# A change to a kernel

A Trainium2 kernel in raw Bass. Each change is traced through the code before it is run; then its result is given, and at the end why.

## The inputs

The reference program's inputs, by name, type and shape:

~~~text
L0_attn_x: float32 [1, 4096, 256]
L0_attn_ln1_g: float32 [256]
L0_attn_ln1_b: float32 [256]
L0_attn_Wqkv: float32 [256, 768]
L0_attn_bqkv: float32 [768]
L0_attn_Wo: float32 [256, 256]
L0_attn_bo: float32 [256]
L0_attn_ln2_g: float32 [256]
L0_attn_ln2_b: float32 [256]
L0_attn_W1: float32 [256, 1024]
L0_attn_b1: float32 [1024]
L0_attn_W2: float32 [1024, 256]
L0_attn_b2: float32 [256]
L0_ffn_rw: float32 [8, 256]
L0_ffn_rb: float32 [8]
L0_ffn_w1: float32 [8, 256, 1024]
L0_ffn_b1: float32 [8, 1024]
L0_ffn_w2: float32 [8, 1024, 256]
L0_ffn_b2: float32 [8, 256]
L0_ffn_sw1: float32 [256, 1024]
L0_ffn_sb1: float32 [1024]
L0_ffn_sw2: float32 [1024, 256]
L0_ffn_sb2: float32 [256]
~~~

## The kernel

This version passes the check below. Parts that the changes do not touch are left out, as marked.

~~~python
import numpy as np
import concourse.bass as bass
from concourse import mybir
from contextlib import ExitStack
F32, BF16, I32 = mybir.dt.float32, mybir.dt.bfloat16, mybir.dt.int32
F32R = mybir.dt.float32r
ACT, ALU, AX = mybir.ActivationFunctionType, mybir.AluOpType, mybir.AxisListType
P = 128
N, D = 4096, 256
H, HD = 16, 16
F, E = 1024, 8
NT = N // P
CH = 512
NC = N // CH
TPC = CH // P
EPS = 1e-5
def root_steps(nc, dve, made, out, var, root, t):
    sem, n = made
    steps = (lambda: nc.vector.reciprocal(out, root),
# ... lines 20 to 23 left out
    for step in steps:
# ... lines 25 to 28 left out
def product(nc, out, lhs, rhs, pick_l, pick_r, n, ready=None):
    terms = [(b, l, r) for b in range(n) for l, r in ((0, 0), (0, 1), (1, 0))]
    for at, (b, l, r) in enumerate(terms):
        if ready and (l, r) == (0, 0):
            ready(b)
        mm = nc.tensor.matmul(out, pick_l(lhs[l], b), pick_r(rhs[r], b), start=(at == 0), stop=(at == len(terms) - 1))
    return mm
def project_tokens(nc, io, scratch, keep):
    x, wqkv, rwT = io["x"], io["wqkv"], io["rwT"]
    with ExitStack() as ctx:
        sb = lambda name, shape, dt=F32: ctx.enter_context(nc.sbuf_tensor("proj_" + name, shape, dt))
        sem = lambda name: ctx.enter_context(nc.semaphore("proj_" + name))
        X = XN = keep["XN"]
        XNs = sb("XNs", [P, TPC, D])
        XNN = sb("XNN", [P, TPC, D])
        XT = sb("XT", [P, 2, CH])
# ... lines 45 to 47 left out
        RW = sb("RW", [P, 2, E])
# ... lines 49 to 55 left out
        QS = sb("QS", [P, 2, 2 * D])
        QR = sb("QR", [P, TPC, 2 * D])
# ... lines 58 to 68 left out
        WRAW = [flat(buf)[:, 0:3 * D] for buf in (QS, YS)]
# ... lines 70 to 85 left out
        ps = ctx.enter_context(nc.psum_tensor("psA", [P, 8, CH], F32))
        TB, QKB, VB, QTB = 0, 2, 4, 6
# ... lines 88 to 99 left out
        consts, first_part = sem("consts"), sem("first_part")
        x_in = [sem(f"x_in{c}") for c in range(NC // 2)]
        xv = x.rearrange("o (t p) d -> p (o t) d", p=P)
        with nc.Block() as block:
            @block.sync
            def _(sp):
                for c in range(NC):
                    sp.dma_start(X[:, TPC * c:TPC * (c + 1), :], xv[:, TPC * c:TPC * (c + 1), :]).then_inc(x_in[c // 2], 16)
                for dst, src in ((WRAW[0], wqkv[0:P, :]),
# ... lines 109 to 112 left out
                                 (BQ[:, :], io["bqkv"].rearrange("(a n) -> a n", a=1).broadcast_to([P, 3 * D])),
                                 (RB[:, :], io["rb"].rearrange("(a n) -> a n", a=1).broadcast_to([P, E])),
# ... lines 115 to 117 left out
                                 (SB2[:, :], io["sb2"].rearrange("(a n) -> a n", a=1).broadcast_to([P, D]))):
# ... lines 119 to 121 left out
                for buf, half in ((QB, 0), (QC, 1)):
                    sp.dma_start(buf[:, :, :].rearrange("p a b -> p (a b)").rearrange("p (f d) -> p f d", d=D),
                                 io["sw2"].rearrange("(h f p) d -> h p f d", p=P, h=2)[half, :, :, :]).then_inc(s2_in, 16)
                with sp.Fori(0, NC) as c:
# ... lines 126 to 138 left out
                sp.wait_ge(y_out, 16 * (NC + 1))
                for half in range(2):
                    sp.wait_ge(v_out[half], 16 * (NT // 2 + 1))
                for u in range(4):
                    sp.wait_ge(p_out[u], 16 * (NC + 1))
            @block.gpsimd
            def _(pool):
                nc.gpsimd.memset(ident[:, :], 0.0).then_inc(consts, 1)
                nc.gpsimd.memset(VA[:, :, :, :], 0.0).then_inc(consts, 1)
                pool.wait_ge(consts, 2)
                nc.gpsimd.affine_select(out=ident[:, :], in_=ident[:, :], compare_op=ALU.not_equal, fill=1.0,
                                        base=0, pattern=[[-1, P]], channel_multiplier=1).then_inc(va_ok, 1)
# ... lines 151 to 155 left out
                with pool.Fori(0, NC) as c:
                    for j in range(TPC):
                        pool.wait_ge(qk_biased, TPC * c + j + 1)
                        pool.wait_ge(rotated, TPC * c + j + 1)
                        nc.gpsimd.tensor_tensor(
                            QC[:, j % 2, :].rearrange("p (h d) -> p h d", d=HD),
                            QB[:, j % 2, :].rearrange("p (h d) -> p h d", d=HD),
                            COS[:, bass.ds(TPC * c + j, 1), :].broadcast_to([P, 2 * H, HD]), ALU.mult).then_inc(cosed, 1)
            @block.vector
            def _(dve):
# ... lines 166 to 172 left out
                for c in range(NC):
                    dve.wait_ge(x_in[c // 2], 32)
                    for t in range(TPC * c, TPC * (c + 1)):
                        nc.vector.bn_stats(ST[:, t, :], X[:, t, :]).then_inc(stats, 1)
# ... lines 177 to 183 left out
                for t in range(NT):
                    nc.vector.tensor_scalar(XN[:, t, :], X[:, t, :], MV[:, t, 0:1], R1[:, t:t + 1],
# ... lines 186 to 200 left out
                def rotate(c, j):
                    dve.wait_ge(cosed, TPC * c + j + 1)
                    dve.wait_ge(sined, 2 * (TPC * c + j + 1))
                    nc.vector.tensor_tensor(QR[:, j, :], QC[:, j % 2, :], QS[:, j % 2, :], ALU.add).then_inc(rotated, 1)
# ... lines 205 to 215 left out
                with dve.Fori(0, NC) as c:
                    for j in range(TPC):
# ... lines 218 to 232 left out
                        qs = QS[:, j % 2, :].rearrange("p (h d) -> p h d", d=HD)
                        for lo, hi in ((0, HD // 2), (HD // 2, 0)):
                            nc.vector.tensor_tensor(qs[:, :, lo:lo + HD // 2], qb[:, :, hi:hi + HD // 2],
                                                    SIN[:, bass.ds(TPC * c + j, 1), lo:lo + HD // 2].broadcast_to([P, 2 * H, HD // 2]),
# ... lines 237 to 255 left out
            def _(act):
# ... lines 257 to 286 left out
                with act.Fori(0, NC) as c:
                    stage_first((c + 1) % NC * TPC)
                    stage_second((c + 1) % NC * TPC)
# ... lines 290 to 300 left out
            def _(pe):
                def transposes(c, hidden):
                    for v, (src, need) in enumerate(((XNs, 1), (XNN, 5))):
                        pe.wait_ge(chunk_in, 5 * c + need)
                        for k in range(2):
                            if hidden is not None:
                                pe.wait_ge(h_act, hidden - 3 + 2 * v + k)
                            for j in range(TPC):
                                mm = nc.tensor.transpose(ps[:, TB + 2 * v + k, j * P:(j + 1) * P], src[:, j, k * P:(k + 1) * P], ident[:, :])
                            mm.then_inc(xposed, 1)
# ... lines 311 to 315 left out
                with pe.Fori(0, NC) as c:
                    pe.wait_ge(xt_ready, 4 * c + 4)
                    pe.wait_ge(nx_lo, 2 * (c + 1))
                    for j in range(TPC):
                        tok = slice(j * P, (j + 1) * P)
# ... lines 321 to 330 left out
                        for k in range(2):
                            mm = nc.tensor.matmul(ps[:, VB + j % 2, D:D + E], XT[:, k, tok], RW[:, k, :], start=(k == 0), stop=(k == 1))
                        mm.then_inc(v_ps, 1)
# ... lines 334 to 343 left out
                    for j in range(TPC):
                        pe.wait_ge(low_made, 4 * c + j + 1)
                        for i in range(TPC):
                            if j == 0:
                                pe.wait_ge(rotated, TPC * c + i + 3)
                            mm = nc.tensor.transpose(ps[:, QTB + j % 2, i * P:(i + 1) * P], QR[:, i, j * P:(j + 1) * P], ident[:, :])
                        mm.then_inc(qt_ps, 1)
# ... lines 351 to 357 left out
def routing(nc, ctx, scratch, keep, ps):
    CAP = N // E
    sb = lambda name, shape, dt=F32: ctx.enter_context(nc.sbuf_tensor("route_" + name, shape, dt))
    sem = lambda name: ctx.enter_context(nc.semaphore("route_" + name))
# ... lines 362 to 376 left out
    R = [sb(f"R{i}", [P, NT]) for i in range(2)]
# ... lines 378 to 384 left out
    consts, cum, link, ohb, slots, sent = sem("r_consts"), sem("r_cum"), sem("r_link"), sem("r_ohb"), sem("r_slots"), sem("r_sent")
    zeroed, zeroed_row = sem("r_zeroed"), sem("r_zeroed_row")
    over_t = lambda ap: ap.rearrange("p (a e) -> p a e", a=1).broadcast_to([P, NT, E])
    over_e = lambda ap: ap.rearrange("p (t a) -> p t a", a=1).broadcast_to([P, NT, E])
# ... lines 389 to 392 left out
    def constants(pool):
        nc.gpsimd.memset(tri[:, :], 1.0).then_inc(consts, 1)
        nc.gpsimd.memset(ones[:, :], 1.0).then_inc(consts, 1)
        nc.gpsimd.memset(ZR[:, :], 0.0).then_inc(zeroed_row, 1)
        pool.wait_ge(consts, 2)
        nc.gpsimd.affine_select(out=tri[:, :], in_=tri[:, :], compare_op=ALU.is_gt, fill=0.0, base=0,
                                pattern=[[1, P]], channel_multiplier=-1).then_inc(consts, 1)
        nc.gpsimd.iota(TOKI[:, :], pattern=[[P, NT]], base=0, channel_multiplier=1).then_inc(consts, 1)
# ... lines 401 to 405 left out
                                         in_=keep["XN"][:, t, :], in_offset=None).then_inc(sent, 16)
        pool.wait_ge(sent, 16 * NT)
    def count(pe):
        for i in range(2):
            pe.wait_ge(ohb, i + 1)
            pe.wait_ge(consts, 4)
            rhs = OHB[:, i, :, :].rearrange("p t e -> p (t e)")
            nc.tensor.matmul(ps[:, 2 * i, 0:NT * E], tri[:, :], rhs, start=True, stop=True).then_inc(cum, 1)
            nc.tensor.matmul(ps[:, 2 * i + 1, 0:NT * E], ones[:, :], rhs, start=True, stop=True).then_inc(cum, 1)
    def choose(dve):
        v = nc.vector
        made = [0]
        def link_up(ins):
            made[0] += 1
            ins.then_inc(link, 1)
            dve.wait_ge(link, made[0])
        def first_of(logits, i):
            link_up(v.tensor_reduce(M[:, :], logits[:, :, :], AX.X, ALU.max))
            link_up(v.tensor_tensor(A[:, :, :], logits[:, :, :], over_e(M[:, :]), ALU.is_equal))
            link_up(v.tensor_tensor(A[:, :, :], A[:, :, :], over_t(W8[:, :]), ALU.mult))
            link_up(v.tensor_reduce(R[i][:, :], A[:, :, :], AX.X, ALU.max))
            link_up(v.tensor_tensor(OH[i][:, :, :], A[:, :, :], over_e(R[i][:, :]), ALU.is_equal))
        def places(i, out):
            psv = lambda b: ps[:, b, 0:NT * E].rearrange("p (t e) -> p t e", e=E)
            dve.wait_ge(cum, 2 * (i + 1))
            link_up(v.tensor_copy(B[:, :, :], psv(2 * i + 1)))
            for e in range(E):
                link_up(v.tensor_tensor_scan(INC[:, :, e], ONE[:, :], B[:, :, e], 0.0, ALU.mult, ALU.add))
            link_up(v.tensor_tensor(B[:, :, :], INC[:, :, :], B[:, :, :], ALU.subtract))
            link_up(v.tensor_tensor(POS[:, :, :], psv(2 * i), B[:, :, :], ALU.add))
        for e in range(E):
            link_up(v.memset(W8[:, e:e + 1], float(E - e)))
        link_up(v.memset(ONE[:, :], 1.0))
        first_of(LG, 0)
        v.tensor_copy(OHB[:, 0, :, :], OH[0][:, :, :]).then_inc(ohb, 1)
        link_up(v.scalar_tensor_tensor(B[:, :, :], OH[0][:, :, :], BIG, LG[:, :, :], ALU.mult, ALU.add))
        first_of(B, 1)
        places(0, POS)
        link_up(v.tensor_tensor(A[:, :, :], OH[0][:, :, :], POS[:, :, :], ALU.mult))
        link_up(v.tensor_reduce(PT1[:, :], A[:, :, :], AX.X, ALU.add))
        link_up(v.tensor_scalar(KEPT[:, :], PT1[:, :], float(CAP), None, ALU.is_lt))
        link_up(v.tensor_scalar(USED[:, :], INC[:, NT - 1, :], float(CAP), None, ALU.min))
        link_up(v.tensor_scalar(OVF[:, :], KEPT[:, :], -1.0, 1.0, ALU.mult, ALU.add))
        v.tensor_tensor(OHB[:, 1, :, :], OH[1][:, :, :], over_e(OVF[:, :]), ALU.mult).then_inc(ohb, 1)
        places(1, POS)
        link_up(v.tensor_tensor(A[:, :, :], POS[:, :, :], over_t(USED[:, :]), ALU.add))
        link_up(v.tensor_tensor(A[:, :, :], A[:, :, :], OH[1][:, :, :], ALU.mult))
        link_up(v.tensor_reduce(PT2[:, :], A[:, :, :], AX.X, ALU.add))
        link_up(v.tensor_scalar(T2[:, :], PT2[:, :], float(CAP), None, ALU.is_lt))
        link_up(v.tensor_tensor(T2[:, :], T2[:, :], OVF[:, :], ALU.mult))
        link_up(v.tensor_tensor(FB[:, :], OVF[:, :], T2[:, :], ALU.subtract))
        for r, pos, gate, out in ((R[0], PT1, KEPT, S1), (R[1], PT2, T2, S2)):
            link_up(v.tensor_scalar(out[:, :], r[:, :], -float(CAP), float(N), ALU.mult, ALU.add))
            link_up(v.tensor_tensor(out[:, :], out[:, :], pos[:, :], ALU.add))
            link_up(v.tensor_tensor(out[:, :], out[:, :], gate[:, :], ALU.mult))
        dve.wait_ge(consts, 4)
        link_up(v.tensor_copy(TOK[:, :], TOKI[:, :]))
        link_up(v.tensor_scalar(TOK[:, :], TOK[:, :], float(N), None, ALU.add))
        link_up(v.tensor_tensor(TOK[:, :], TOK[:, :], FB[:, :], ALU.mult))
        link_up(v.tensor_tensor(S1[:, :], S1[:, :], S2[:, :], ALU.add))
        link_up(v.tensor_tensor(S1[:, :], S1[:, :], TOK[:, :], ALU.add))
        link_up(v.tensor_copy(SLOT[:, :], S1[:, :]))
        link_up(v.tensor_scalar(S1[:, :], S1[:, :], float(N - 1), None, ALU.min))
        link_up(v.tensor_copy(TAKE[:, :], S1[:, :]))
        link_up(v.tensor_scalar(KEPT[:, :], FB[:, :], -1.0, 1.0, ALU.mult, ALU.add))
        dve.sem_inc(slots, 1)
    return zero_places, constants, send_rows, count, choose, zeroed_row, ZR
HG = 4
NG = H // HG
TILE = P // 2
MROW, MROWS = 32, 4
TERMS = ((0, 0, 0), (HD, 0, 1), (MROW + MROWS, 1, 0))
KROWS = HD * len(TERMS) + MROWS
BIG = -1e30
def key_blocks(c):
    full = [(kb, 0) for kb in range(TPC * c + 1)]
    short = [(TPC * c + r, r) for r in reversed(range(1, TPC))]
    order = []
    for at, unit in enumerate(full):
        order.append(unit)
# ... lines 486 to 496 stand in the diff
        upto.append([])
        for k, (_, r) in enumerate(units[i]):
            room = min(room, 1.0) + PACE * (TPC - r) / TPC
            while at < end(i + 1 + AHEAD) and room >= cost[at]:
                room -= cost[at]
                at += 1
            if k >= len(units[i]) - 3:
                at = max(at, end(i + 2))
            if (i, k) == (LS - 1, len(units[i]) - 1):
                at = end(LS + AHEAD)
            upto[i].append(at)
    return upto
def attend(nc, io, scratch, keep):
    qk = scratch["qkp"].rearrange("s (w g b t d) n -> s w g t d b n", w=2, g=NG, b=2, t=2)
    vv = scratch["v"].rearrange("(t p) (g n) -> g p t n", p=P, g=NG)
    ao = scratch["ao"].rearrange("(g h d) n -> g h d n", g=NG, h=HG)
    den = scratch["den"].rearrange("(g h) n -> g h n", g=NG)
# ... lines 514 to 520 stand in the diff
    s_base = [1 + sum(2 * len(u) + 1 for u in units[:i]) for i in range(LS + 1)]
    u_base = [sum(len(u) for u in units[:i]) for i in range(LS + 1)]
    j_base = [sum(len(j) for j in jobs[:i]) for i in range(LS + 1)]
    ahead = [(m, n) for m in range(LS + AHEAD) for n in range(len(jobs[m % LS]))]
    upto = max_pass_pace(steps, units, jobs, j_base)
    RING = 3
    rows_at = lambda i: len(units[i]) - 2
    s_of = lambda i, k, pair: s_base[i] + 2 * k + pair + (1 if k > rows_at(i) else 0)
    s_rows = lambda i: s_base[i] + 2 * (rows_at(i) + 1)
    with ExitStack() as ctx:
        sb = lambda name, shape, dt=F32: ctx.enter_context(nc.sbuf_tensor("attn_" + name, shape, dt))
        sem = lambda name: ctx.enter_context(nc.semaphore("attn_" + name))
# ... lines 533 to 547 stand in the diff
        kv_in = [[sem(f"kv{w}_in{c}") for c in range(NC)] for w in range(2)]
        rows_set, early, consts, masks, ones_made, ones_in, stepped = sem("rows_set"), sem("early"), sem("consts"), sem("masks"), sem("ones_made"), sem("ones_in"), sem("stepped")
        scored, expd, pv_done, ou_ready = sem("scored"), sem("expd"), sem("pv_done"), sem("ou_ready")
        maxed, reduced, negmax, mparts = sem("maxed"), sem("reduced"), sem("negmax"), sem("mparts")
        ou_out = [sem("ou_out0"), sem("ou_out1")]
        zero_places, constants, send_rows, count, choose, zero_row, ZR = routing(nc, ctx, scratch, keep, ps)
        zeros_row = ZR[0:MROWS, :].rearrange("p (a n) -> p a n", a=1).broadcast_to([MROWS, 2 * CH // D, D])
        with nc.Block() as block:
            @block.sync
            def _(sp):
                def load_q(group, i):
                    c = steps[i % LS][1]
                    for t in range(2):
                        for r, a, _ in TERMS:
                            sp.dma_start(QS[TILE * t + r:TILE * t + r + HD, i % 4, :, :].bitcast(F32),
                                         qk[a, 0, bass.ds(group, 1), t, :, :, c * CH:(c + 1) * CH].rearrange("g d b n -> (g d) b n")).then_inc(q_in[i % 4], 16)
                        sp.dma_start(QS[TILE * t + MROW:TILE * t + MROW + MROWS, i % 4, :, :].bitcast(F32).rearrange("p b (x n) -> p (b x) n", n=D),
                                     zeros_row).then_inc(q_in[i % 4], 16)
                def load_k(w, group, c):
                    for t in range(2):
                        for r, _, a in TERMS:
                            sp.dma_start(KS[w][TILE * t + r:TILE * t + r + HD, :, c * CH:(c + 1) * CH].bitcast(F32),
                                         qk[a, 1, bass.ds(group, 1), t, :, :, c * CH:(c + 1) * CH].rearrange("g d b n -> (g d) b n")).then_inc(kv_in[w][c], 16)
                def load_v(w, group, c):
                    sp.dma_start(V[w][:, TPC * c:TPC * (c + 1), :],
                                 vv[bass.ds(group, 1), :, TPC * c:TPC * (c + 1), :].rearrange("g p t n -> (g p) t n")).then_inc(kv_in[w][c], 16)
                def store_sums(first, i):
                    w, c = steps[i]
                    for h in range(HG):
                        sp.dma_start(ao[bass.ds(first + w, 1), h, :, c * CH:(c + 1) * CH].rearrange("g r n -> (g r) n"),
                                     OU[32 * h:32 * h + HD, i % 2, :]).then_inc(ou_out[i % 2], 16)
                        sp.dma_start(den[bass.ds(first + w, 1), h:h + 1, c * CH:(c + 1) * CH].rearrange("g r n -> (g r) n"),
                                     OU[32 * h + HD:32 * h + HD + 1, i % 2, :]).then_inc(ou_out[i % 2], 16)
                sp.wait_ge(ones_made, 4)
# ... lines 582 to 589 stand in the diff
                        load_q(0, c)
                    load_k(0, 0, c)
                    load_v(0, 0, c)
                zero_places(sp)
                sp.dma_start(keep["W1"][:, :, :], io["w1"][0, :, :].rearrange("(k p) f -> p k f", p=P)).then_inc(early, 16)
                sp.dma_start(keep["W2"][:, :, :], io["w2"][0, :, :].rearrange("(f p) d -> p f d", p=P)).then_inc(early, 16)
                with sp.Fori(0, NG // 2) as g:
                    here = sp.snap(g * 2)
                    after = sp.snap((g + 1) % (NG // 2) * 2)
                    for i in range(LS):
                        sp.wait_ge(scored, g * S_PER + s_base[i])
                        sp.sem_inc(stepped, 1)
                        load_q(here + steps[i + 1 + AHEAD][0] if i + 1 + AHEAD < LS else after, i + 1 + AHEAD)
                        if i == 0:
                            sp.wait_ge(pv_done, g * U_PER + RING)
                            sp.sem_inc(stepped, 1)
                            for c in range(NC):
                                load_k(1, here + 1, c)
                                load_v(1, here + 1, c)
                        if i == NC + 1:
                            sp.wait_ge(pv_done, g * U_PER + RING + u_base[NC])
                            sp.sem_inc(stepped, 1)
                            for c in range(NC):
                                load_k(0, after, c)
                                load_v(0, after, c)
                        if i > 0:
                            sp.wait_ge(ou_ready, g * LS + i + 1)
                            sp.sem_inc(stepped, 1)
                            store_sums(here, i - 1)
                    sp.wait_ge(ou_ready, g * LS + LS + 1)
                    sp.sem_inc(stepped, 1)
                    store_sums(here, LS - 1)
                sp.wait_ge(early, 32)
                for half in range(2):
                    sp.wait_ge(ou_out[half], 32 * HG * (NG * NC // 2 + 1))
                for s in range(4):
                    sp.wait_ge(q_in[s], 128 * (LS // 4 * (NG // 2) + (1 if s <= AHEAD else 0)))
                for c in range(NC):
                    for w in range(2):
                        sp.wait_ge(kv_in[w][c], 112 * (NG // 2 + 1 - w))
            @block.gpsimd
            def _(pool):
                for b in range(2):
                    nc.gpsimd.memset(ONES[:, b, :], float(b)).then_inc(ones_made, 1)
                pool.wait_ge(ones_made, 2)
                for b in range(2):
# ... lines 636 to 671 stand in the diff
                        pe.wait_ge(expd, used)
                    for t in range(2):
                        for j in range(TPC):
                            mm = nc.tensor.matmul(ps[TILE * t + MROW:TILE * t + MROW + MROWS, 2 * (s % 2), j * P:(j + 1) * P],
                                                  MH[:, i % 4, j, t, :, :].rearrange("p b s -> p (b s)"), idb[:, :], start=True, stop=True)
                    mm.then_inc(scored, 1)
                def scores(g, i, k, pair):
                    w, c = steps[i]
                    kb, r = units[i][k]
                    s = s_of(i, k, pair)
                    if s > 1:
                        pe.wait_ge(expd, g * S_PER + s - 1)
                    if k == 0 and pair == 0:
                        pe.wait_ge(rows_set, g * LS + i + 1)
                        pe.wait_ge(expd, g * S_PER + (s_rows(i - 1) if i > 0 else 0) + 1)
                    for t in range(2):
                        rows = slice(TILE * t, TILE * t + KROWS)
# ... lines 689 to 696 stand in the diff
                    kb, r = units[i][k]
                    pe.wait_ge(expd, g * S_PER + s_of(i, k, 1) + 1)
                    if k == 0:
                        pe.wait_ge(ou_ready, g * LS + i + 1)
                    u = u_base[i] + k
                    for h in range(HG):
                        mm = nc.tensor.matmul(ps[32 * h:32 * (h + 1), PV, r * P:CH], V[w][:, kb, 32 * h:32 * (h + 1)],
                                              PB[:, u % RING, h, r * P:CH], start=(k == 0), stop=(k == len(units[i]) - 1))
                    mm.then_inc(pv_done, 1)
# ... lines 706 to 716 stand in the diff
                    at = j_base[AHEAD]
                    for i in range(LS):
                        def ask(count):
# ... lines 720 to 726 stand in the diff
                            scores(g, i, k, 0)
                            ask(at + new // 4)
                            scores(g, i, k, 1)
                            ask(upto[i][k] - new // 2)
                            if k == rows_at(i):
                                max_rows(i + 1, s_rows(i), g * S_PER + s_rows(i) - 1, g * LS + i + 2)
                            if behind is not None:
                                weigh(g, *behind)
                            behind = (i, k)
                            ask(upto[i][k])
                    weigh(g, *behind)
            @block.scalar
            def _(act):
                def rows(i, s, need):
                    act.wait_ge(scored, need)
                    for t in range(2):
                        rows = slice(TILE * t + MROW, TILE * t + MROW + MROWS)
                        nc.scalar.activation(QS[rows, i % 4, :, :], ps[rows, 2 * (s % 2):2 * (s % 2) + 1, :].broadcast_to([MROWS, 2, CH]),
                                             ACT.Copy).then_inc((rows_set, expd)[t], 1)
                def sums(g, i):
                    act.wait_ge(pv_done, RING + g * U_PER + u_base[i + 1])
                    act.wait_ge(ou_out[i % 2], 32 * HG * (g * (LS // 2) + i // 2 + 1))
                    nc.scalar.activation(OU[:, i % 2, :], ps[:, PV, :], ACT.Copy).then_inc(ou_ready, 1)
                act.sem_inc(ou_out[0], 32 * HG)
                act.sem_inc(ou_out[1], 32 * HG)
                act.wait_ge(q_in[0], 128)
                rows(0, 0, 1)
                with act.Fori(0, NG // 2) as g:
                    for i in range(LS):
                        for k in range(len(units[i])):
                            kb, r = units[i][k]
                            u = u_base[i] + k
                            for pair in range(2):
                                s = s_of(i, k, pair)
                                act.wait_ge(scored, g * S_PER + s + 1)
                                if pair == 0:
                                    act.wait_ge(pv_done, g * U_PER + u + 1)
                                nc.scalar.activation(PB[:, u % RING, 2 * pair:2 * pair + 2, r * P:CH],
                                                     ps[:, 2 * (s % 2):2 * (s % 2) + 2, r * P:CH], ACT.Exp, scale=HD ** -0.5).then_inc(expd, 1)
                            if k == rows_at(i):
                                rows(i + 1, s_rows(i), g * S_PER + s_rows(i) + 1)
                            if k == 0 and i > 0:
                                sums(g, i - 1)
                    sums(g, LS - 1)
# ... lines 771 to 780 stand in the diff
                        dve.wait_ge(mparts, before)
                    slot = m % 4
                    nc.vector.tensor_reduce(NM[:, slot, :], MX[:, slot, :, 0:steps[m % LS][1] + 1], AX.X, ALU.max, negate=True).then_inc(negmax, 1)
                    dve.wait_ge(negmax, 2 * before + 1)
                    nm = NM[:, slot, :].rearrange("p (j b t) -> p j t b", b=2, t=2)
                    nc.vector.tensor_copy(MH[:, slot, :, :, :, 0], nm).then_inc(negmax, 1)
                    dve.wait_ge(negmax, 2 * before + 2)
                    nc.vector.tensor_tensor(MH[:, slot, :, :, :, 1], nm, MH[:, slot, :, :, :, 0], ALU.subtract).then_inc(mparts, 1)
                choose(dve)
                for m in range(AHEAD):
                    for n, job in enumerate(jobs[m], j_base[m]):
                        reduce_job(m, n, n + 1, job)
                    finish(m, j_base[m + 1], m)
                with dve.Fori(0, NG // 2) as g:
                    for m in range(AHEAD, LS + AHEAD):
                        first = j_base[m] if m < LS else J_PER + j_base[m - LS]
                        dve.wait_ge(negmax, 2 * (g * LS + m))
                        for off, job in enumerate(jobs[m % LS], first):
                            reduce_job(m, off, g * J_PER + off + 1, job)
                        finish(m, g * J_PER + first + len(jobs[m % LS]), g * LS + m)
def networks(nc, io, scratch, keep, kind):
    experts, dense = kind == "experts", kind == "dense"
    FBK = F // P
    KX = D // P
    QW = 4
    with ExitStack() as ctx:
        sb = lambda name, shape, dt=F32: ctx.enter_context(nc.sbuf_tensor(f"{name}_{kind}", shape, dt))
        sem = lambda name: ctx.enter_context(nc.semaphore(f"{kind}_{name}"))
        EB = E if experts else 1
        XI = sb("XI", [P, TPC, D])
        XF = sb("XF", [P, KX, CH])
        XH, XL = sb("XH", [P, KX, CH], F32R), sb("XL", [P, KX, CH], F32R)
        W1, W2, W1H, W1L, W2H, W2L = [keep[name] for name in ("W1", "W2", "W1H", "W1L", "W2H", "W2L")]
        B1 = sb("B1", [P, EB, FBK])
        B2 = sb("B2", [P, EB, D])
        HT = sb("HT", [P, FBK, CH])
        HH, HL = sb("HH", [P, FBK, CH], F32R), sb("HL", [P, FBK, CH], F32R)
        Y = sb("Y", [P, TPC, D])
        X1, MV, ident = keep["XN"], keep["MV"], keep["ident"]
        ps = ctx.enter_context(nc.psum_tensor(f"ps_{kind}", [P, 8, CH], F32))
        TB, YB, OB = 0, 4, (6, 7, 2, 3)
        b_in, x_in, w2_hi, w2_lo = sem("b_in"), sem("x_in"), sem("w2_hi"), sem("w2_lo")
        xposed, x_sb, x_hi, x_lo = sem("xposed"), sem("x_sb"), sem("x_hi"), sem("x_lo")
        h_ps, h_act, h_hi, h_lo = sem("h_ps"), sem("h_act"), sem("h_hi"), sem("h_lo")
        y_ps, y_taken, y_done, y_out = sem("y_ps"), sem("y_taken"), sem("y_done"), sem("y_out")
        stepped = sem("stepped")
        if experts:
            w1_in, w1_hi, w1_lo, w2_in = sem("w1_in"), sem("w1_hi"), sem("w1_lo"), sem("w2_in")
            AO, DN, AT = sb("AO", [P, 2, CH]), sb("DN", [P, 2, CH]), sb("AT", [P, 2, CH])
            RC = sb("RC", [P, CH])
            WO, BO = sb("WO", [P, 2, D]), sb("BO", [P, D])
            ST = sb("ST", [P, NT, 6])
            wo_in, den_in, inv, inv_out, ao_in = sem("wo_in"), sem("den_in"), sem("inv"), sem("inv_out"), sem("ao_in")
            at_ready, o_ps, o_sum, x1_ready, st_ready, mv_ready = sem("at"), sem("o_ps"), sem("o_sum"), sem("x1"), sem("st"), sem("mv")
        if dense:
            G2 = sb("G2", [P, 2, KX])
            SD, VE, RD, TN = [sb(n, [P, NT]) for n in ("SD", "VE", "RD", "TN")]
            XR = sb("XR", [P, TPC, D])
            YS, YG = sb("YS", [P, TPC, D]), sb("YG", [P, TPC, D])
            G = sb("G", [P, TPC, D])
            TI = sb("TI", [P, TPC], I32)
            xi_ready, y_sum = sem("xi"), sem("y_sum")
            index, indexed, root, product_made, ys_in, yg_in, kept, mixed, gated = sem("index"), sem("indexed"), sem("root"), sem("product"), sem("ys_in"), sem("yg_in"), sem("kept"), sem("mixed"), sem("gated")
        nb = 2 if experts else 4
        row = lambda ap, n: ap.rearrange("(a n) -> a n", a=1).broadcast_to([P, n])
        tile = lambda buf, i, j: buf[:, bass.ds(TPC * i + j, 1), :].rearrange("p a d -> p (a d)")
        quarter = lambda w, q: w[:, :, :].rearrange("p a b -> p (a b)")[:, q * KX * F // QW:(q + 1) * KX * F // QW]
        with nc.Block() as block:
            @block.sync
            def _(sp):
                def load_x(i):
                    sp.dma_start(XI[:, :, :], scratch["xs"][bass.ds(i * CH, CH), :].rearrange("(j p) d -> p j d", p=P)).then_inc(x_in, 16)
                def load_sums(i):
                    sp.dma_start(AO[:, :, :], scratch["ao"].rearrange("(k p) n -> p k n", p=P)[:, :, bass.ds(i * CH, CH)]).then_inc(ao_in, 16)
                    for h in range(H):
                        r = h % (H // 2) * HD
                        sp.dma_start(DN[r:r + HD, h // (H // 2), :], scratch["inv"][h:h + 1, bass.ds(i * CH, CH)].broadcast_to([HD, CH])).then_inc(ao_in, 16)
                sp.sem_inc(y_ps, TPC)
                sp.sem_inc(y_done, TPC)
                if experts:
# ... lines 861 to 879 left out
                with sp.Fori(0, NC) as i:
                    after = sp.snap((i + 1) % NC)
# ... lines 882 to 908 left out
                sp.wait_ge(y_out, 16 * (NC + 1))
                if experts:
                    sp.wait_ge(x_in, 16 * (NC + 1))
                    sp.wait_ge(ao_in, 16 * (H + 1) * (NC + 1))
                    sp.wait_ge(w1_in, 16 * (NC + 1))
                    sp.wait_ge(w2_in, 16 * (NC + 1))
            @block.gpsimd
            def _(pool):
# ... lines 917 to 925 left out
                with pool.Fori(0, NC) as i:
# ... lines 927 to 948 left out
            def _(pe):
                def transposes():
                    for k in range(KX):
                        for j in range(TPC):
                            mm = nc.tensor.transpose(ps[:, TB + k, j * P:(j + 1) * P], XI[:, j, k * P:(k + 1) * P], ident[:, :])
                        mm.then_inc(xposed, 1)
                pe.wait_ge(*((x_in, 16) if experts else (xi_ready, TPC)))
                transposes()
                with pe.Fori(0, NC) as i:
# ... lines 958 to 967 left out
                    if experts:
                        pe.wait_ge(at_ready, 2 * (i + 2))
                        for j in range(TPC):
# ... lines 971 to 975 left out
                            for k in range(2):
                                mm = nc.tensor.matmul(ps[:, OB[j], 0:D], AT[:, k, j * P:(j + 1) * P], WO[:, k, :], start=(k == 0), stop=(k == 1))
                            mm.then_inc(o_ps, 1)
# ... lines 979 to 985 left out
            def _(act):
# ... lines 987 to 1009 left out
                with act.Fori(0, NC) as i:
# ... lines 1011 to 1028 left out
            def _(dve):
# ... lines 1030 to 1056 left out
                with dve.Fori(0, NC) as i:
# ... lines 1058 to 1062 left out
                    if dense:
                        dve.wait_ge(xposed, KX * (i + 1))
                        center((i + 1) % NC)
                    cut(HT, HH, HL, FBK, FBK * i, h_act, h_hi, h_lo)
                    if dense:
                        dve.wait_ge(ys_in, 16 * (i + 1))
                        dve.wait_ge(yg_in, 16 * TPC * (i + 1))
                        for j in range(TPC):
                            at = bass.ds(TPC * i + j, 1)
                            nc.vector.tensor_scalar(YG[:, j, :], YG[:, j, :], keep["KEPT"][:, at], None, ALU.mult).then_inc(kept, 1)
                        for j in range(TPC):
                            at = bass.ds(TPC * i + j, 1)
                            dve.wait_ge(kept, TPC * i + j + 1)
                            nc.vector.scalar_tensor_tensor(YS[:, j, :], YS[:, j, :], keep["FB"][:, at], YG[:, j, :], ALU.mult, ALU.add).then_inc(mixed, 1)
# ... lines 1077 to 1116 left out
        sb = lambda name, shape, dt=F32: ctx.enter_context(nc.sbuf_tensor(name, shape, dt))
# ... lines 1118 to 1156 left out
~~~

## The check

Each version is built for the chip and then run in the instruction-level simulator with its race detector on. The run must end, and the outputs must be finite and agree with the reference within bounds. A version can fail by a data race, a semaphore race, a deadlock, NaN or inf, wrong values, a read of memory that it has not written, or a refusal by the build. The simulator fills memory that was never written with NaN and refuses most reads of bytes that still belong to an earlier tile.

## Change 1, to the kernel above

~~~diff
--- before.py
+++ after.py
@@ -486,11 +486,15 @@
         if at < len(short) and c > 0:
             order.append(short[at])
     return order if c > 0 else full + short
+def diagonal_jobs(c):
+    paired = TPC // 2 if c > 0 else 1
+    wide = [(j, (t, t + 2), c) for j in range(paired) for t in range(2)]
+    return wide + [(j, (h,), c) for j in range(paired, TPC) for h in range(HG)]
 AHEAD = 2
 PACE = 4.5
 def max_pass_pace(steps, units, jobs, j_base):
     LS = len(steps)
-    cost = [(TPC if kc < steps[m % LS][1] else j + 1) / TPC for m in range(LS + AHEAD) for j, _, kc in jobs[m % LS]]
+    cost = [len(hs) * (TPC if kc < steps[m % LS][1] else j + 1) / TPC for m in range(LS + AHEAD) for j, hs, kc in jobs[m % LS]]
     end = lambda m: j_base[m] if m <= LS else j_base[LS] + j_base[m - LS]
     at, room, upto = end(AHEAD), 0.0, []
     for i in range(LS):
@@ -514,7 +518,7 @@
     steps = [(0, c) for c in range(NC)] + [(1, c) for c in reversed(range(NC))]
     LS = len(steps)
     units = [key_blocks(c) for _, c in steps]
-    jobs = [[(j, h, kc) for kc in range(c + 1) for j in range(TPC) for h in range(HG)] for _, c in steps]
+    jobs = [[(j, (h,), kc) for kc in range(c) for j in range(TPC) for h in range(HG)] + diagonal_jobs(c) for _, c in steps]
     S_PER = sum(2 * len(u) + 1 for u in units)
     J_PER = sum(len(j) for j in jobs)
     U_PER = sum(len(u) for u in units)
@@ -533,15 +537,16 @@
         KS = [sb(f"KS{w}", [P, 2, N], F32R) for w in range(2)]
         V = [sb(f"V{w}", [P, NT, HG * 2 * HD]) for w in range(2)]
         QS = sb("QS", [P, 4, 2, CH], F32R)
-        ONES = sb("ONES", [MROWS, 2, CH])
+        ONES = sb("ONES", [MROWS, 2, P])
         PB = sb("PB", [P, RING, HG, CH])
         MX = sb("MX", [P, 4, TPC * HG, NC])
         NM = sb("NM", [P, 4, TPC * HG])
         MH = sb("MH", [P, 4, TPC, 2, 2, 2], BF16)
         OU = sb("OU", [P, 2, CH])
         idb = sb("idb", [P, P], BF16)
-        mask_qk = sb("mask_qk", [P, P], BF16)
-        mask_kq = sb("mask_kq", [P, P], BF16)
+        later_qk = [sb(f"later_qk{half}", [P, P], BF16) for half in range(2)]
+        later_kq = [sb(f"later_kq{half}", [P, P], BF16) for half in range(2)]
+        hide = sb("hide", [P, 2, TILE], BF16)
         ps = ctx.enter_context(nc.psum_tensor("psB", [P, 8, CH], F32))
         PV, MB = 4, 5
         q_in = [sem(f"q_in{s}") for s in range(4)]
@@ -582,8 +587,8 @@
                 for w in range(2):
                     for t in range(2):
                         for b in range(2):
-                            sp.dma_start(KS[w][TILE * t + MROW:TILE * t + MROW + MROWS, b, :].bitcast(F32).rearrange("p (x n) -> p x n", n=CH),
-                                         ONES[:, b:b + 1, :].broadcast_to([MROWS, NC, CH])).then_inc(ones_in, 16)
+                            sp.dma_start(KS[w][TILE * t + MROW:TILE * t + MROW + MROWS, b, :].bitcast(F32).rearrange("p (x n) -> p x n", n=P),
+                                         ONES[:, b:b + 1, :].broadcast_to([MROWS, NT, P])).then_inc(ones_in, 16)
                 sp.wait_ge(zero_row, 1)
                 for c in range(NC):
                     if c <= AHEAD:
@@ -636,36 +641,65 @@
                     nc.gpsimd.memset(ONES[0:2, b, :], float(1 - b)).then_inc(ones_made, 1)
                 constants(pool)
                 nc.gpsimd.memset(idb[:, :], 0.0).then_inc(consts, 1)
-                nc.gpsimd.memset(mask_qk[:, :], 0.0).then_inc(consts, 1)
-                nc.gpsimd.memset(mask_kq[:, :], 0.0).then_inc(consts, 1)
-                pool.wait_ge(consts, 3)
+                nc.gpsimd.memset(hide[:, :, :], 0.0).then_inc(masks, 1)
+                for half in range(2):
+                    nc.gpsimd.memset(later_qk[half][:, :], 1.0).then_inc(masks, 1)
+                    nc.gpsimd.memset(later_kq[half][:, :], 1.0).then_inc(masks, 1)
+                pool.wait_ge(consts, 1)
+                pool.wait_ge(masks, 5)
                 nc.gpsimd.affine_select(out=idb[:, :], in_=idb[:, :], compare_op=ALU.not_equal, fill=1.0, base=0,
                                         pattern=[[-1, P]], channel_multiplier=1).then_inc(masks, 1)
-                nc.gpsimd.affine_select(out=mask_qk[:, :], in_=mask_qk[:, :], compare_op=ALU.is_ge, fill=BIG, base=0,
-                                        pattern=[[-1, P]], channel_multiplier=1).then_inc(masks, 1)
-                nc.gpsimd.affine_select(out=mask_kq[:, :], in_=mask_kq[:, :], compare_op=ALU.is_ge, fill=BIG, base=0,
-                                        pattern=[[1, P]], channel_multiplier=-1).then_inc(masks, 1)
-                pool.wait_ge(masks, 3)
+                for t in range(2):
+                    pool.wait_ge(masks, 6 + 5 * t)
+                    rows = slice(TILE * t, TILE * (t + 1))
+                    nc.gpsimd.affine_select(out=hide[rows, :, :], in_=hide[rows, :, :], compare_op=ALU.not_equal, fill=BIG, base=0,
+                                            pattern=[[0, 2], [-1, TILE]], channel_multiplier=1).then_inc(masks, 1)
+                    for half in range(2):
+                        nc.gpsimd.affine_select(out=later_qk[half][rows, :], in_=later_qk[half][rows, :], compare_op=ALU.is_gt, fill=0.0,
+                                                base=TILE * half, pattern=[[-1, P]], channel_multiplier=1).then_inc(masks, 1)
+                        nc.gpsimd.affine_select(out=later_kq[half][rows, :], in_=later_kq[half][rows, :], compare_op=ALU.is_gt, fill=0.0,
+                                                base=-TILE * half, pattern=[[1, P]], channel_multiplier=-1).then_inc(masks, 1)
+                pool.wait_ge(masks, 16)
                 send_rows(pool)
             @block.tensor
             def _(pe):
                 def max_job(reads, i, off, job, used, q_need):
-                    j, h, kc = job
+                    j, hs, kc = job
                     w, c = steps[i % LS]
                     width = CH if kc < c else P * (j + 1)
-                    if h == 0 and j == 0 and kc == 0:
+                    if hs[0] == 0 and j == 0 and kc == 0:
                         pe.wait_ge(q_in[i % 4], q_need)
-                    if h == 0 and j == 0:
+                    if hs[0] == 0 and j == 0:
                         pe.wait_ge(kv_in[w][kc], 112 * (reads + 1))
                     if used is not None:
                         pe.wait_ge(reduced, used)
                     bank = MB + off % 3
-                    rows, b = slice(TILE * (h % 2), TILE * (h % 2) + KROWS), h // 2
-                    mm = nc.tensor.matmul(ps[:, bank, 0:width], QS[rows, i % 4, b, j * P:(j + 1) * P],
-                                          KS[w][rows, b, kc * CH:kc * CH + width], start=True, stop=(kc < c))
-                    if kc == c:
-                        mm = nc.tensor.matmul(ps[:, bank, width - P:width], idb[:, :], mask_qk[:, :], start=False, stop=True)
-                    mm.then_inc(maxed, 1)
+                    for at, h in enumerate(hs):
+                        rows, b = slice(TILE * (h % 2), TILE * (h % 2) + KROWS), h // 2
+                        mm = nc.tensor.matmul(ps[:, bank, at * width:(at + 1) * width], QS[rows, i % 4, b, j * P:(j + 1) * P],
+                                              KS[w][rows, b, kc * CH:kc * CH + width], start=(at == 0), stop=(kc < c))
+                    return mm
+                def hide_later_keys(off, job, half):
+                    j, hs, _ = job
+                    t, n, width = hs[0] % 2, len(hs), P * (j + 1)
+                    first = width - P + TILE * half
+                    out = ps[:, MB + off % 3, 0:n * width].rearrange("p (h n) -> p h n", h=n)[:, :, first:first + TILE]
+                    rows = slice(TILE * t, TILE * (t + 1))
+                    return nc.tensor.matmul(out, later_qk[half][rows, :], hide[rows, 0:n, :], start=False, stop=(half == 1))
+                def max_jobs(reads, i, off, at, used, q_need):
+                    if at % 2 == 1 and jobs[i % LS][at][2] == steps[i % LS][1]:
+                        return
+                    if jobs[i % LS][at][2] < steps[i % LS][1]:
+                        max_job(reads, i, off, jobs[i % LS][at], used(0), q_need).then_inc(maxed, 1)
+                        return
+                    both = jobs[i % LS][at:at + 2]
+                    for n, job in enumerate(both):
+                        max_job(reads, i, off + n, job, used(n), q_need)
+                    for half in range(2):
+                        for n, job in enumerate(both):
+                            mm = hide_later_keys(off + n, job, half)
+                            if half == 1:
+                                mm.then_inc(maxed, 1)
                 def max_rows(i, s, used, need):
                     pe.wait_ge(mparts, need)
                     if used is not None:
@@ -689,8 +723,11 @@
                         mm = nc.tensor.matmul(ps[:, 2 * (s % 2) + t, r * P:CH], KS[w][rows, pair, kb * P:(kb + 1) * P],
                                               QS[rows, i % 4, pair, r * P:CH], start=True, stop=(kb < TPC * c))
                     if kb >= TPC * c:
-                        for t in range(2):
-                            mm = nc.tensor.matmul(ps[:, 2 * (s % 2) + t, r * P:(r + 1) * P], idb[:, :], mask_kq[:, :], start=False, stop=True)
+                        for half in range(2):
+                            for t in range(2):
+                                rows = slice(TILE * t, TILE * (t + 1))
+                                mm = nc.tensor.matmul(ps[:, 2 * (s % 2) + t, r * P + TILE * half:r * P + TILE * (half + 1)],
+                                                      later_kq[half][rows, :], hide[rows, 0, :], start=False, stop=(half == 1))
                     mm.then_inc(scored, 1)
                 def weigh(g, i, k):
                     w = steps[i][0]
@@ -706,11 +743,12 @@
                 pe.sem_inc(ou_ready, 1)
                 pe.sem_inc(pv_done, RING)
                 count(pe)
-                pe.wait_ge(masks, 3)
+                pe.wait_ge(masks, 16)
                 pe.wait_ge(ones_in, 16 * 8)
                 for m in range(AHEAD):
-                    for n, job in enumerate(jobs[m], j_base[m]):
-                        max_job(0, m, n, job, n - 2 if n > 2 else None, 128)
+                    for at in range(len(jobs[m])):
+                        off = j_base[m] + at
+                        max_jobs(0, m, off, at, lambda n: off + n - 2 if off + n > 2 else None, 128)
                 max_rows(0, 0, None, 1)
                 with pe.Fori(0, NG // 2) as g:
                     behind = None
@@ -720,7 +758,7 @@
                             nonlocal at
                             while at < count:
                                 m, n = ahead[at]
-                                max_job(g + m // LS, m, at, jobs[m % LS][n], g * J_PER + at - 2, 128 * (LS // 4 * g + m // 4 + 1))
+                                max_jobs(g + m // LS, m, at, n, lambda more: g * J_PER + at + more - 2, 128 * (LS // 4 * g + m // 4 + 1))
                                 at += 1
                         for k in range(len(units[i])):
                             new = upto[i][k] - at
@@ -771,10 +809,12 @@
             @block.vector
             def _(dve):
                 def reduce_job(m, off, need, job):
-                    j, h, kc = job
-                    w = CH if kc < steps[m % LS][1] else P * (j + 1)
+                    j, hs, kc = job
+                    n, w = len(hs), CH if kc < steps[m % LS][1] else P * (j + 1)
+                    first = HG * j + hs[0]
                     dve.wait_ge(maxed, need)
-                    nc.vector.tensor_reduce(MX[:, m % 4, HG * j + h, kc:kc + 1], ps[:, MB + off % 3, 0:w], AX.X, ALU.max).then_inc(reduced, 1)
+                    nc.vector.tensor_reduce(MX[:, m % 4, first:first + 2 * n - 1:2, kc], ps[:, MB + off % 3, 0:n * w].rearrange("p (h n) -> p h n", h=n),
+                                            AX.X, ALU.max).then_inc(reduced, 1)
                 def finish(m, all_jobs, before):
                     dve.wait_ge(reduced, all_jobs)
                     if not isinstance(before, int) or before > 0:
~~~

### Trace

1. Hunks in order.
 - `diagonal_jobs`: job tuples become (j, heads, kc). `cost` scales by `len(hs)`, and `jobs` is off-diagonal singles plus `diagonal_jobs(c)`.
 - Buffers: `ONES` shrinks to [4, 2, 128]. `mask_qk`/`mask_kq` give way to `later_qk`, `later_kq` (two each) and `hide`.
 - SP: the DMA of ones rows into `KS` uses 32 pieces of 128.
 - Pool: new memsets and selects; `consts` goes to 1 and `masks` to 16.
 - PE: `max_job` over a head tuple, `hide_later_keys`, `max_jobs`; banks 5 to 7; `maxed`, `reduced`.
 - PE `scores`: masking by halves in banks 0 to 3.
 - PE prologue and `ask`: both call `max_jobs`. DVE `reduce_job`: reduces n heads into a strided `MX` slice.

2. Job counts. For c = 0, `paired` is 1: two wide jobs and 3*4 singles, 14. For c > 0: four wide and 8 singles, 12, after 16c off-diagonal jobs. Every `j_base` is therefore even, and each diagonal run starts at an even index. Pairs are (j,(0,2)) with (j,(1,3)), or (j,0) with (j,1), or (j,2) with (j,3). No pair crosses a step.

3. Does the bank rotation survive the loop edge? `bank = MB + off % 3`, and `at` restarts at `j_base[AHEAD]` each trip of g. J_PER = 2*(14 + 16*28 + 7*12) = 2*546 = 1092 = 3*364. Job J_PER + x has the bank of job x, so PE and DVE agree. With `paired` = 2 at c = 0 the total would be 1088, which is not a multiple of 3; the special case is what keeps the rotation.

4. Shapes. Wide j = 0 writes 2*128 = 256 columns; wide j = 1 writes 2*256 = 512 columns, exactly one 2 KiB bank. Single j = 3 writes 512. Nothing crosses a bank.

5. The second head of a wide job has `start=(at == 0)` False. Does it add to stale sums? The Trainium skill, page on PSUM, says a first-flag matmul clears the written bits of the whole bank over the quadrants it writes, and that a later matmul without it overwrites where bits are clear. Both matmuls have 128 output partitions, so all four quadrants are cleared, and columns width to 2*width are overwritten. The hide matmul then finds the bits set and adds. Two open groups sit in banks off%3 and (off+1)%3, so neither clears the other.

6. Row tiles. Heads t and t+2 have `h % 2` = t, so both read rows 64t to 64t+51. `hide_later_keys` uses `t = hs[0] % 2` and rows 64t to 64t+63. One bank thus sees one row tile during a job; the paired job uses the other row tile and another bank. In `scores`, bank `2 * (s % 2) + t` takes the main product and both halves from row tile t. The rule against two row tiles in one bank at once is kept.

7. Mask values. `hide` holds BIG where p - x == 0 in each 64-row tile. `later_qk[half]` keeps 1 where 64*half + p - q > 0, so the product puts BIG at key p + 64*half exactly when key > query. `later_kq[half]` keeps 1 where -64*half + key - p > 0, again key > query with query = p + 64*half. Columns: `first = width - P + TILE * half` per head, and r*P + 64*half in `scores`; two halves cover 128 columns. The old masks kept q >= k, the same set. Zero terms are 0 * -1e30 = 0, finite.

8. Do the selects at partition 64 count channels from the slice start? The code gives t = 1 the same bases as t = 0, so the value must be relative to the operand's first partition. The Trainium skill does not say for this operation. It remains a doubt: an absolute count would leave `hide[64:128]` zero. The `base` and `pattern` describe an operand of 64 partitions, and relative counting is the reading under which they are consistent.

9. Pool ordering. `hide` plus four memsets bring `masks` to 5; `consts` reaches 1 from `idb`. `wait_ge(masks, 5)` needs all five. The `idb` select makes 6; the t = 0 wait on 6 then adds 1 + 4, giving 11 = 6 + 5*1 for t = 1; the end is 16. Pool and PE both wait for 16, so every mask byte is written before any matmul reads it. No other line in this function waits on `consts` or on the old count 3.

10. `max_jobs` and `maxed`. An off-diagonal job increments once. A pair emits products for both, half 0 of both, then half 1 of each with an increment, so two jobs give two increments in order; the odd index returns at once. The TensorE page states that matmuls finish in program order, so `maxed` >= off + 1 means job off is complete, its own half 1 included. DVE waits `g * J_PER + off + 1`.

11. Bank reuse and deadlock. First trips: off = 0, 1, 2 wait for nothing; off = 3 (second of the pair 2, 3) waits `reduced` >= 1, job 0, in the same bank. In the loop, the second job of pair at waits g*J_PER + at - 1, meaning job at - 2 is reduced. That job was already emitted, and DVE needs only its `maxed`, so no cycle forms. Last trip: `at` ends at `end(LS + AHEAD)`, an even index.

12. Can `ask` stop at an odd count and emit a job early? Yes, by one job of the same step. Its q and kv waits were taken at the first job: `hs[0] == 0 and j == 0` is met by the wide (0,(0,2)) job of the diagonal, and for c = 0 the q wait is met there too. QS slot reuse by `load_q` waits for `scored` of step i - 1, behind that step's max jobs on PE. `max_rows(i + 1)` needs jobs through `end(i + 2)`; `upto` forces that from k = len - 3, before `rows_at`. A wide j = 1 costs 2*2/4 = 1, no dearer than a full job.

13. Closure names: `max_job` has its own `at`; both lambdas are called before `at` or `off` changes; `nonlocal at` still binds the engine function's variable.

14. `reduce_job`: `first = HG * j + hs[0]`, slice first:first+2n-1:2. Heads (1,3), j = 1: 5:8:2 gives 5 and 7. Single j = 3, h = 3: 15:16:2 gives 15. The input [P, n, w] reduces to [P, n], matching the output, with one PSUM input on VectorE. Each (j, h, kc) entry read by `finish` is written once.

15. `ONES`: destination `n=P` gives 4096/128 = 32 = NT pieces, source broadcast [4, 32, 128]. Eight DMAs still give 128 on `ones_in`. `ones_made` 4 precedes them. SBUF shrinks by 3072 bytes for `ONES` and grows by 768 for masks.

16. Operand legality: bf16 lhsT [64, 128] and rhs [64, n, 64] share start partition 0 or 64; the output lies in one PSUM bank with element steps along the partition only.

17. Weighing: the riskiest new access is the unflagged second-head write into a shared bank; the whole-bank clear by `start=(at == 0)` closes it, and J_PER = 1092 closes the rotation. The remaining doubt is the channel origin in step 8. The forecast is a pass.

Verdict before the run: it passes the check (chance of passing: 83 in 100).

### Result

The version passed the check. It also gave the right result on a Trainium2 chip.

## Why change 1 passed

A near version failed with a data race:

~~~text
RaceCondition: Serialization hazard (Pool instruction with Q7 core 4 reading SBUF partitions 64-79 then Pool instruction with Q7 core 0 reading SBUF partitions 64-79): the earlier instruction is Pool instruction #69 and engine Pool is only synchronized with Pool instructions through #68 when the current instruction issues; two Q7 cores both reading, or both writing, the same 16 SBUF partitions at the same time can corrupt data and hang the Pool engine (seen on trn2 hardware). Make the Pool engine wait for the earlier instruction's completion before it issues the current one.
Earlier instruction:
[cut]
~~~

From that version to this one:

~~~diff
--- before.py
+++ after.py
@@ -488,6 +488,7 @@
     return order if c > 0 else full + short
 def diagonal_jobs(c):
-    wide = [(j, (t, t + 2), c) for j in range(TPC // 2) for t in range(2)]
-    return wide + [(j, (h,), c) for j in range(TPC // 2, TPC) for h in range(HG)]
+    paired = TPC // 2 if c > 0 else 1
+    wide = [(j, (t, t + 2), c) for j in range(paired) for t in range(2)]
+    return wide + [(j, (h,), c) for j in range(paired, TPC) for h in range(HG)]
 AHEAD = 2
 PACE = 4.5
@@ -650,4 +651,5 @@
                                         pattern=[[-1, P]], channel_multiplier=1).then_inc(masks, 1)
                 for t in range(2):
+                    pool.wait_ge(masks, 6 + 5 * t)
                     rows = slice(TILE * t, TILE * (t + 1))
                     nc.gpsimd.affine_select(out=hide[rows, :, :], in_=hide[rows, :, :], compare_op=ALU.not_equal, fill=BIG, base=0,
@@ -658,4 +660,5 @@
                         nc.gpsimd.affine_select(out=later_kq[half][rows, :], in_=later_kq[half][rows, :], compare_op=ALU.is_gt, fill=0.0,
                                                 base=-TILE * half, pattern=[[1, P]], channel_multiplier=-1).then_inc(masks, 1)
+                pool.wait_ge(masks, 16)
                 send_rows(pool)
             @block.tensor
@@ -675,5 +678,5 @@
                         rows, b = slice(TILE * (h % 2), TILE * (h % 2) + KROWS), h // 2
                         mm = nc.tensor.matmul(ps[:, bank, at * width:(at + 1) * width], QS[rows, i % 4, b, j * P:(j + 1) * P],
-                                              KS[w][rows, b, kc * CH:kc * CH + width], start=True, stop=(kc < c))
+                                              KS[w][rows, b, kc * CH:kc * CH + width], start=(at == 0), stop=(kc < c))
                     return mm
                 def hide_later_keys(off, job, half):
~~~

The riskiest place is the Pool mask setup. The deciding rule is the message's: two Q7 cores reading, or writing, the same 16 SBUF partitions at once is a hazard, and a Pool instruction's cores are counted from its operand's start partition.

The select on `idb[:, :]` starts at 0, so core 4 reads partitions 64-79. A `t = 1` select starts at 64, so core 0 reads them. The near version had only the wait for the memsets before both. Its #69 is likely the `idb` select, the only one of these selects that reaches core 4, and the later one likely the first `t = 1` select on `hide`. The cut message does not name the pair.

`pool.wait_ge(masks, 6 + 5 * t)` prevents it: five memsets plus the `idb` select make 6, so the select is complete before any half-height select issues. At `t = 1` the wait is 11. The hazard is real on trn2.

Three more changes separate the versions; none was run alone. `pool.wait_ge(masks, 16)` puts back before `send_rows(pool)` the wait on the last mask select that the old kernel had as `pool.wait_ge(masks, 3)`. `start=(at == 0)` keeps the second head from clearing the first head's written bits, by the PSUM page. `paired` keeps J_PER at 1092, a multiple of 3. With 1088, remainder 2, the next trip's `reduced` wait, sized for a job three back, would not cover the latest user of its bank.

The trace in hindsight. Steps 3 and 5 closed two of the risks that the near version had: 2*(14 + 448 + 84) = 1092 and the bank-wide clear. Step 3's link "so PE and DVE agree" is weak: both index by the same `off` whatever the total, and what needs the multiple of 3 is the `reduced` wait.

Step 9 counted 6, 11 and 16 correctly but closed only on the matmul reads; it did not ask which Q7 core reads partitions 64-79, the hazard that the wait of 6 prevents. Step 8 was left open; the right result, on the chip too, supports channels counted from the slice's start, since otherwise `hide[64:128]` would stay zero.

To carry over. When a Pool instruction over all 128 partitions is followed by one whose operand starts at partition 64, map the Q7 cores from each start and check for a completion wait between them. When heads begin to share a PSUM bank, check the start flags and the bank rotation's total too.
